# PSUM bank placement and ordering for the last images' projection, transpose and feed-forward stages

A Trainium2 kernel in raw Bass, reviewed for correctness before it was run.

## The reference

~~~python
import numpy as np
import jax
import jax.numpy as jnp
def _softmax(x, axis=-1):
    return jax.nn.softmax(x, axis=axis)
def _gelu(x):
    return jax.nn.gelu(x, approximate=True)
def _silu(x):
    return jax.nn.silu(x)
def _sigmoid(x):
    return jax.nn.sigmoid(x)
def _layernorm(x, axis=-1, eps=1e-05):
    m = jnp.mean(x, axis=axis, keepdims=True)
    v = jnp.var(x, axis=axis, keepdims=True)
    return (x - m) / jnp.sqrt(v + eps)
def _scatter_add(tgt, idx, src, axis=0):
    return tgt.at[idx].add(src)
def _segment_sum(src, seg, n):
    return jax.ops.segment_sum(src, seg, n)
kernel_name = 'mk_vit_tower_d1_tok_img1024_r4_cdf952'
def setup_inputs(seed: int=0):
    np.random.seed(seed)
    _w = jnp.asarray
    def _rec_inputs():
        import jax
        import jax.numpy as jnp
        _rk = jax.random.key(seed)
        x = jax.random.uniform(jax.random.fold_in(_rk, 1), (16, 3, 256, 256), jnp.float32, 0.0, 1)
        return x
    x = _rec_inputs()
    def _L0_tok_setup():
        import jax, jax.numpy as jnp
        import numpy as np
        _GRAY_W = (0.2989, 0.587, 0.114)
        key = jax.random.key(seed)
        x = jax.random.uniform(key, (32, 3, 256, 256), dtype=jnp.float32)
        sx = jnp.array([[-3.0, 0.0, 3.0], [-10.0, 0.0, 10.0], [-3.0, 0.0, 3.0]], dtype=jnp.float32)
        scharr = jnp.stack([sx, sx.T])[:, None, :, :]
        return {'x': x, 'scharr': scharr}
    _L0_tok_all = _L0_tok_setup()
    _L0_tok_in = {k: v for k, v in _L0_tok_all.items() if k in ('scharr',)}
    del _L0_tok_all
    def _L0_attn_setup():
        import math
        import jax, jax.numpy as jnp
        import numpy as np
        D_MODEL = 256
        N_HEADS = 16
        D_K = D_MODEL // N_HEADS
        D_C = 64
        B, S = (2, 512)
        key = jax.random.key(seed)
        ks = jax.random.split(key, 7)
        sd = lambda fan_in: 1.0 / math.sqrt(fan_in)
        return {'x': jax.random.normal(ks[0], (B, S, D_MODEL), dtype=jnp.float32), 'W_dq': jax.random.uniform(ks[1], (D_MODEL, D_C), minval=-sd(D_MODEL), maxval=sd(D_MODEL), dtype=jnp.float32), 'W_uq': jax.random.uniform(ks[2], (D_C, N_HEADS * D_K), minval=-sd(D_C), maxval=sd(D_C), dtype=jnp.float32), 'W_dkv': jax.random.uniform(ks[3], (D_MODEL, D_C), minval=-sd(D_MODEL), maxval=sd(D_MODEL), dtype=jnp.float32), 'W_uk': jax.random.uniform(ks[4], (D_C, N_HEADS * D_K), minval=-sd(D_C), maxval=sd(D_C), dtype=jnp.float32), 'W_uv': jax.random.uniform(ks[5], (D_C, N_HEADS * D_K), minval=-sd(D_C), maxval=sd(D_C), dtype=jnp.float32), 'W_o': jax.random.uniform(ks[6], (N_HEADS * D_K, D_MODEL), minval=-sd(N_HEADS * D_K), maxval=sd(N_HEADS * D_K), dtype=jnp.float32)}
    _L0_attn_all = _L0_attn_setup()
    _L0_attn_in = {k: v for k, v in _L0_attn_all.items() if k in ('W_dq', 'W_uq', 'W_dkv', 'W_uk', 'W_uv', 'W_o')}
    del _L0_attn_all
    def _L0_ffn_setup():
        import jax, jax.numpy as jnp
        import numpy as np
        key = jax.random.key(seed)
        kx, kw = jax.random.split(key)
        x = jax.random.normal(kx, (32, 1024, 256), dtype=jnp.float32)
        weight = jax.random.normal(kw, (256, 256), dtype=jnp.float32) * 0.01
        return {'x': x, 'weight': weight}
    _L0_ffn_all = _L0_ffn_setup()
    _L0_ffn_in = {k: v for k, v in _L0_ffn_all.items() if k in ('weight',)}
    del _L0_ffn_all
    return {'x': x, 'L0_tok_scharr': _L0_tok_in['scharr'], 'L0_attn_W_dq': _L0_attn_in['W_dq'], 'L0_attn_W_uq': _L0_attn_in['W_uq'], 'L0_attn_W_dkv': _L0_attn_in['W_dkv'], 'L0_attn_W_uk': _L0_attn_in['W_uk'], 'L0_attn_W_uv': _L0_attn_in['W_uv'], 'L0_attn_W_o': _L0_attn_in['W_o'], 'L0_ffn_weight': _L0_ffn_in['weight']}
def reference(x, L0_tok_scharr, L0_attn_W_dq, L0_attn_W_uq, L0_attn_W_dkv, L0_attn_W_uk, L0_attn_W_uv, L0_attn_W_o, L0_ffn_weight):
    import jax
    import jax.numpy as jnp
    def _L0_tok_ref(x, scharr):
        import jax, jax.numpy as jnp
        import numpy as np
        _GRAY_W = (0.2989, 0.587, 0.114)
        w = jnp.asarray(_GRAY_W, dtype=x.dtype)
        gray = jnp.einsum('bchw,c->bhw', x, w)[:, None]
        edges = jax.lax.conv_general_dilated(gray, scharr, window_strides=(1, 1), padding='SAME', dimension_numbers=('NCHW', 'OIHW', 'NCHW'))
        abs_edges = jnp.sqrt(jnp.square(edges))
        edge = abs_edges.sum(axis=1) / 2
        return edge
    def _L0_attn_ref(x, W_dq, W_uq, W_dkv, W_uk, W_uv, W_o):
        import math
        import jax, jax.numpy as jnp
        import numpy as np
        D_MODEL = 256
        N_HEADS = 16
        D_K = D_MODEL // N_HEADS
        D_C = 64
        B, S = (2, 512)
        Bx, Sx, _ = x.shape
        c_q = x @ W_dq
        Q = (c_q @ W_uq).reshape(Bx, Sx, N_HEADS, D_K)
        c_kv = x @ W_dkv
        K = (c_kv @ W_uk).reshape(Bx, Sx, N_HEADS, D_K)
        V = (c_kv @ W_uv).reshape(Bx, Sx, N_HEADS, D_K)
        scores = jnp.einsum('bqhd,bkhd->bhqk', Q, K) / math.sqrt(D_K)
        causal = jnp.tril(jnp.ones((Sx, Sx), dtype=bool))
        scores = jnp.where(causal, scores, -jnp.inf)
        attn = jax.nn.softmax(scores, axis=-1)
        out = jnp.einsum('bhqk,bkhd->bqhd', attn, V).reshape(Bx, Sx, N_HEADS * D_K)
        return out @ W_o
    def _L0_ffn_ref(x, weight):
        import jax, jax.numpy as jnp
        import numpy as np
        b_weight = jnp.sign(weight)
        return jnp.einsum('bsi,oi->bso', x, b_weight)
    h = _L0_tok_ref(x, L0_tok_scharr)
    h = h + _L0_attn_ref(_layernorm(h, axis=-1), L0_attn_W_dq, L0_attn_W_uq, L0_attn_W_dkv, L0_attn_W_uk, L0_attn_W_uv, L0_attn_W_o)
    h = h + _L0_ffn_ref(_layernorm(h, axis=-1), L0_ffn_weight)
    return h
_drawn_inputs = setup_inputs
def setup_inputs(seed=0):
    import zlib
    import numpy as np
    out = dict(_drawn_inputs(seed))
    spreads = {}
    factors = {'L0_attn_W_dq': 8.0, 'L0_attn_W_uq': 8.0, 'L0_attn_W_uk': 8.0}
    for name, (base, spread) in spreads.items():
        noise = np.random.default_rng([zlib.crc32(name.encode()), seed]).standard_normal(out[name].shape)
        drawn = base * np.exp(spread * noise) if base else spread * noise
        out[name] = jnp.asarray(drawn.astype(out[name].dtype))
    for name, factor in factors.items():
        out[name] = (out[name] * factor).astype(out[name].dtype)
    return out
~~~

## The kernel before

This version failed with a data race:

~~~text
PsumBankConflict: PSUM bank conflict (core 0): DVE READ(bank) and the earlier PE WRITE(bank) both use PSUM bank 2, partitions 0-31, and nothing orders them: the earlier instruction is PE instruction #2614 and engine DVE is only synchronized with PE instructions through #2612. Two engines may not access one 2048-byte PSUM bank within the same 32-partition quadrant at the same time, reads included and whether or not their bytes overlap (here partitions 0-127 on PE and 0-127 on DVE): the bank is one single-ported RAM per partition and the hardware does not arbitrate. On trn2 the NEFF runs to completion and NRT reports TRAINIUM_NC_ERROR_TYPE_PSUM_COLLISION (NRT_EXEC_COMPLETED_WITH_ERR, code 1004), a colliding read can return corrupted data and a colliding Activation or DVE write is mostly dropped; measured for every pairing of a PE write, an Activation read or write and a DVE read or write in one block, clean across quadrants and across banks. Order the two with a semaphore wait, or put them on different banks. (neuron-cc's scheduler fences such pairs, in a pass concourse does not run; Tile serializes the accesses to each PSUM bank.)
Prior Instruction I-7516 :  PE Matmult out=[dt.float32@bank_set+1280:[[4096, 128], [1, 256]]] in=[dt.float32@w_out_set+256:[[512, 128], [1, 256]], dt.float32@a_t_set+896:[[1024, 128], [1, 128]]] start_tensor_calc=False stop_tensor_calc=True tile_size=(128, 128) tile_position=(0, 0)  update:S[proj_done]++1
[cut]
~~~

Parts that the change does not touch are left out, as marked.

~~~python
import concourse.bass as bass
from concourse import mybir
from contextlib import ExitStack
F32 = mybir.dt.float32
BF16 = mybir.dt.bfloat16
ALU = mybir.AluOpType
ACT = mybir.ActivationFunctionType
AX = mybir.AxisListType
P = 128
IMAGES = 16
CH = 3
S = 256
D = 256
T = S // P
DC = 64
H = 16
DK = D // H
GRAY = (0.2989, 0.587, 0.114)
EPS = 1e-5
TAPS = 3
FILTERS = 2
RB = 32
NB = S // RB
RI = RB + TAPS - 1
KC = TAPS * RI
FOOT = TAPS * RB
ROW_LOADS = TAPS + RI - RB
W2 = D + 2
PARTS = 3
SLOTS = 2 * PARTS
SLOTS_OF_PART = (slice(0, 5, 4), slice(1, 6, 4), slice(2, 4))
PRODUCTS = 6
FROM_Q = ((0, 0), (1, 0), (0, 2))
FROM_K = ((4, 1), (4, 1), (3, 1))
OPERAND_LOADS = len(FROM_Q) + len(FROM_K)
KQ = PRODUCTS * DK
KM = KQ + PARTS
G = 4
NG = H // G
HALF = H // T
VW = 32
NQ = S // VW
MASK = -3.0e38
SCALE = DK ** -0.5
FIRST = -4
LAST = IMAGES + 2
H_RING = 5
V_RING = 4
ST_RING = 3
ON_VECTOR = 2
BY_SCALAR = 5
# ... lines 52 to 60 left out
def build(nc, x, scharr, w_dq, w_uq, w_dkv, w_uk, w_uv, w_o, w_ffn, out):
    gray_dram = nc.dram_tensor("gray_padded", [IMAGES, S + 2, W2], F32, kind="Internal").ap()
    parts_dram = nc.dram_tensor("qk_parts", [IMAGES, SLOTS, T, P, S], BF16, kind="Internal").ap()
    with ExitStack() as ctx:
        def sb(name, shape, dt=F32):
            return ctx.enter_context(nc.sbuf_tensor(name, shape, dt))
        def sem(name):
            return ctx.enter_context(nc.semaphore(name))
# ... lines 69 to 77 left out
        w_v = sb("w_v", [P, D])
        w_out = sb("w_out", [P, T, D])
        w_sign = sb("w_sign", [P, T, D])
        power = sb("power", [P, T])
        taps = sb("taps", [P, FILTERS, TAPS])
        taps_row = sb("taps_row", [FOOT, FILTERS, TAPS, TAPS])
        diag = sb("diag", [P, TAPS, RB])
        zeros = sb("zeros", [IMAGES, W2])
        first = sb("first", [P, 1])
        raw_qk = sb("raw_qk", [P, D])
# ... lines 88 to 93 left out
        edge = sb("edge", [P, T, FILTERS, D])
        h_ring = sb("h_ring", [P, H_RING, T, D])
        stats = sb("stats", [P, T, 6])
        mv = sb("mv", [P, T, 2])
# ... lines 98 to 112 left out
        top_rows = sb("top_rows", [PARTS * HALF, S], BF16)
        probs = sb("probs", [P, NG, G, S + P])
        u = sb("u", [P, T, 2, NQ, VW])
        recip = sb("recip", [P, T, 2, NQ])
        attn = sb("attn", [P, T, NQ, 2, DK])
        a_t = sb("a_t", [P, 2, T, S])
        y = sb("y", [P, 2, T, D])
        stats2 = sb("stats2", [P, T, 6])
# ... lines 121 to 123 left out
        rstd2 = sb("rstd2", [P, T])
        shift2 = sb("shift2", [P, T])
        yn = sb("yn", [P, T, D])
        yn_t = sb("yn_t", [P, T, S])
        z = sb("z", [P, 2, T, D])
        bank = ctx.enter_context(nc.psum_tensor("bank", [P, 8, 512], F32))
        ps_hi = bank[:, 0:2, :].rearrange("p b (h s) -> p (b h) s", s=S)
        ps_edge = bank[:, 0:2, :].rearrange("p t (f w) -> p t f w", f=FILTERS)
        ps_edge2 = bank[:, 3:5, :].rearrange("p t (f w) -> p t f w", f=FILTERS)
        ps_lo = bank[:, 2, :].rearrange("p (h s) -> p h s", s=P)
        ps_k0 = bank[:, 3:5, :].rearrange("p b (h s) -> p (b h) s", s=S)
        ps_k1 = bank[:, 5, :].rearrange("p (h s) -> p h s", s=P)
        ps_mt = bank[:, 5, :].bitcast(BF16)
        ps_o = bank[:, 6, 0:S]
        ps_yt = bank[:, 6, :].rearrange("p (c s) -> p c s", c=T)
        ps_xt = bank[:, 6, :].rearrange("p (c s) -> p c s", c=T)
        ps_c = bank[:, 6, 0:S]
        ps_v = bank[:, 7, :].rearrange("p (t d) -> p t d", t=T)
        ps_z = bank[:, 7, :].rearrange("p (t d) -> p t d", t=T)
        ps_y = bank[:, 7, :].rearrange("p (t d) -> p t d", t=T)
        ps_qk = [bank[:, 7 - i, :].rearrange("p (t s) -> p t s", t=T) for i in range(2)]
        ps_last = bank[:, 2, :].rearrange("p (t d) -> p t d", t=T)
        ps_w = bank[:, 7, :].rearrange("p (c o) -> p c o", c=T)
        taps_in = sem("taps_in")
        taps_ready = sem("taps_ready")
        ones_drawn = sem("ones_drawn")
        ones_in = sem("ones_in")
        ffn_in = sem("ffn_in")
        up_in = sem("up_in")
        weights_in = sem("weights_in")
        cleared = sem("cleared")
        out_in = sem("out_in")
        zeroed = sem("zeroed")
        edges_out = sem("edges_out")
        warmed = sem("warmed")
        drawn = sem("drawn")
        bordered = sem("bordered")
        band_step = sem("band_step")
        band_ready = sem("band_ready")
        compared = sem("compared")
        signed = sem("signed")
        turned = sem("turned")
        up_ready = sem("up_ready")
# ... lines 167 to 205 left out
        lo_done = sem("lo_done")
        max_hi_done = sem("max_hi_done")
        max_lo_done = sem("max_lo_done")
        cut = [sem(f"cut{i}") for i in range(4)]
# ... lines 210 to 240 left out
        def _(sp):
# ... lines 242 to 289 left out
            def store_z(n):
                if n == IMAGES - 1:
                    for t in range(T):
                        sp.wait_ge(z_done if t else top_z_done, n + 1 if t else 1)
                        sp.dma_start(out[n, t * P:(t + 1) * P, :], z[:, n % 2, t, :]).then_inc(z_out[n % 2], 16)
                    return
# ... lines 296 to 307 left out
            def load_outputs():
                sp.dma_start(raw_w[:, :, :], w_ffn.rearrange("(t p) i -> p t i", p=P)).then_inc(ffn_in, 16)
                sp.dma_start(w_out[:, :, :], w_o.rearrange("(t p) n -> p t n", p=P)).then_inc(out_in, 16)
            load_x(0)
            load_taps()
# ... lines 313 to 337 left out
            for i in range(1, LAST + 1):
# ... lines 339 to 355 left out
                if live(i + 4):
                    load_rows(i + 4)
            sp.wait_ge(z_out[0], 16 * IMAGES // 2)
            sp.wait_ge(z_out[1], 16 * (IMAGES // 2 + 1))
        @block.gpsimd
        def _(pool):
# ... lines 362 to 396 left out
            def scale_x(n):
                pool.wait_ge(mv_done, T * (n + 1))
                need(pool, xn_done, T * n)
                pool.tensor_scalar(var[:, :], mv[:, :, 1], EPS, None, ALU.add).then_inc(var_done, 1)
                pool.tensor_scalar(less[:, :], mv[:, :, 0], -1.0, None, ALU.mult).then_inc(less_done, 1)
                pool.wait_ge(var_done, n + 1)
                pool.tensor_tensor(rstd[:, :], var[:, :], power[:, :], ALU.pow).then_inc(rstd_done, 1)
# ... lines 404 to 406 left out
            def scale_y(n):
                pool.wait_ge(mv2_done, T * (n + 1))
                need(pool, yn_done, T * n)
                pool.tensor_scalar(var2[:, :], mv2[:, :, 1], EPS, None, ALU.add).then_inc(var2_done, 1)
                pool.tensor_scalar(less2[:, :], mv2[:, :, 0], -1.0, None, ALU.mult).then_inc(less2_done, 1)
                pool.wait_ge(var2_done, n + 1)
                pool.tensor_tensor(rstd2[:, :], var2[:, :], power[:, :], ALU.pow).then_inc(rstd2_done, 1)
# ... lines 414 to 421 left out
            def cut_max(n, hf):
                k = 2 * n + hf + 1
                half = top[:, :, hf, :, :].rearrange("p t i x -> p t (i x)")
                pool.wait_ge(max_hi_done, NG * n + 2 * hf + 2)
                pool.wait_ge(max_lo_done, NG * n + 2 * hf + 2)
                need(pool, mt_done, k - 1)
                pool.tensor_copy(top_parts[:, :, 0, :], half).then_inc(cut[0], 1)
# ... lines 429 to 494 left out
        def _(act):
# ... lines 496 to 517 left out
            def both_edges(n):
                need(act, h_done, n)
                for t in range(T):
                    act.wait_ge(filters_done, T * n + t + 1)
                    nc.scalar.activation(edge[:, t, :, :], (ps_edge2 if n == 2 else ps_edge)[:, t, :, :], ACT.Abs).then_inc(abs_done, 1)
            def normalize_x(n):
                act.wait_ge(shift_done, n + 1)
                need(act, xt_done, n)
                for t in range(T):
                    nc.scalar.activation(xn[:, t, :], h_ring[:, n % H_RING, t, :], ACT.Identity,
                                         bias=shift[:, t:t + 1], scale=rstd[:, t:t + 1]).then_inc(xn_done, 1)
            def copy_xt(n):
                act.wait_ge(xt_done, n + 1)
                need(act, c_done, n)
                nc.scalar.copy(xn_t[:, :, :], ps_xt).then_inc(xt_copied, 1)
            def copy_c(n):
                act.wait_ge(c_done, n + 1)
                need(act, v_done, n)
                nc.scalar.copy(c_t[:, :], ps_c).then_inc(c_copied, 1)
            def first_part(n):
                need(act, parts_out[n % 2], 2 * 16 * (n // 2))
                need(act, third_out[n % 2], 16 * (n // 2))
                act.wait_ge(qk_done, n + 1)
                for i in (1, 0):
                    nc.scalar.copy(parts[:, n % 2, 4 * i, :, :], ps_qk[i]).then_inc(part0_done, 1)
            def second_part_halves(n):
                for k, i in enumerate((1, 0)):
                    act.wait_ge(rest_done, 2 * n + k + 1)
                    nc.scalar.copy(parts[:, n % 2, 1 + 4 * i, :, :], rest[:, i, :, :]
                                   ).then_inc(part1_done if k else key_part1_done, 1)
            def second_part(n):
                act.wait_ge(rest_done, 2 * (n + 1))
                nc.scalar.copy(parts[:, n % 2, SLOTS_OF_PART[1], :, :], rest[:, :, :, :]).then_inc(part1_done, 1)
            def copy_v(n):
                act.wait_ge(v_done, n + 1)
                act.wait_ge(ones_set, 1)
                need(act, o_done, NG * upto(n - V_RING))
                nc.scalar.copy(v_ring[:, n % V_RING, :, :, 0:DK],
                               ps_v.rearrange("p t (h d) -> p t h d", d=DK)).then_inc(v_copied, 1)
            def copy_max_rows(n, hf):
                act.wait_ge(mt_done, 2 * n + hf + 1)
                need(act, row_in[0], 16 * (n + hf))
                need(act, row_in[1], 16 * n)
                nc.scalar.copy(top_rows[:, :], ps_mt[0:PARTS * HALF, 0:S]).then_inc(mt_copied, 1)
                act.wait_ge(mt_copied, 2 * n + hf + 1)
                act.dma_start(q_st[KQ:KM, n % ST_RING, hf, :, :], top_rows[:, :]).then_inc(row_in[hf], 16)
            def exp_first(n, g):
                at = NG * n + g
                act.wait_ge(k0_done, at + 1)
                need(act, o_done, at - NG + 1)
                nc.scalar.activation(probs[:, g, :, 0:S], ps_k0, ACT.Exp, scale=SCALE).then_inc(exp0_done, 1)
            def exp_second(n, g):
                at = NG * n + g
                act.wait_ge(capped, at + 1)
                nc.scalar.activation(probs[:, g, :, S:S + P], ps_k1, ACT.Exp, scale=SCALE).then_inc(exp1_done, 1)
            def normalize_y(n):
                act.wait_ge(shift2_done, n + 1)
                need(act, yt_done, n)
                for t in range(T):
                    nc.scalar.activation(yn[:, t, :], y[:, n % 2, t, :], ACT.Identity,
                                         bias=shift2[:, t:t + 1], scale=rstd2[:, t:t + 1]).then_inc(yn_done, 1)
            def copy_yt(n):
                act.wait_ge(yt_done, n + 1)
                need(act, ffn_done, n)
                nc.scalar.copy(yn_t[:, :, :], ps_yt).then_inc(yt_copied, 1)
            act.wait_ge(warmed, 1)
            nc.scalar.activation(first[:, :], first[:, :], ACT.Copy)
            act.wait_ge(bordered, 1)
            first_gray(0)
            first_gray(1)
            load_projections()
            set_ones()
            both_edges(0)
            normalize_x(0)
            first_gray(2)
            copy_xt(0)
            copy_c(0)
            first_gray(3)
            first_part(0)
            second_part_halves(0)
            both_edges(1)
            copy_v(0)
            normalize_x(1)
            copy_xt(1)
            copy_c(1)
            first_part(1)
# ... lines 604 to 658 left out
        def _(dve):
# ... lines 660 to 685 left out
            def make_signs():
                dve.wait_ge(ffn_in, 16)
                nc.vector.tensor_scalar(above[:, :, :], raw_w[:, :, :], 0.0, None, ALU.is_gt).then_inc(compared, 1)
                dve.wait_ge(compared, 1)
                nc.vector.scalar_tensor_tensor(signs[:, :, :], raw_w[:, :, :], 0.0, above[:, :, :],
                                               ALU.is_lt, ALU.subtract).then_inc(signed, 1)
            def copy_signs():
                dve.wait_ge(turned, 1)
                nc.vector.tensor_scalar(w_sign[:, :, :], ps_w, -1.0, None, ALU.mult).then_inc(sign_ready, 1)
            def rest_of_gray(n):
                g = gray[:, n % 2, :, 1:D + 1]
# ... lines 697 to 702 left out
            def measure_h(n):
                dve.wait_ge(h_done, n + 1)
                for t in range(T):
                    nc.vector.bn_stats(stats[:, t, :], h_ring[:, n % H_RING, t, :]).then_inc(stats_done, 1)
                need(dve, shift_done, n)
                for t in range(T):
                    dve.wait_ge(stats_done, T * n + t + 1)
                    nc.vector.bn_aggr(mv[:, t, :], stats[:, t, :]).then_inc(mv_done, 1)
            def sum_and_scale(n):
                for t in range(T):
                    dve.wait_ge(abs_done, T * n + t + 1)
                    nc.vector.tensor_tensor(h_ring[:, n % H_RING, t, :], edge[:, t, 0, :], edge[:, t, 1, :],
                                            ALU.add).then_inc(h_done if t else top_h_done, 1)
                    dve.wait_ge(h_done if t else top_h_done, n + 1)
                    nc.vector.bn_stats(stats[:, t, :], h_ring[:, n % H_RING, t, :]).then_inc(stats_done, 1)
                need(dve, xn_done, T * n)
                for t in range(T):
                    dve.wait_ge(stats_done, T * n + t + 1)
                    nc.vector.bn_aggr(mv[:, t, :], stats[:, t, :]).then_inc(mv_done, 1)
                dve.wait_ge(mv_done, T * (n + 1))
                nc.vector.tensor_scalar(var[:, :], mv[:, :, 1], EPS, None, ALU.add).then_inc(var_done, 1)
                dve.wait_ge(rstd_done, n + 1)
                nc.vector.scalar_tensor_tensor(shift[:, :], mv[:, :, 0], -1.0, rstd[:, :],
                                               ALU.mult, ALU.mult).then_inc(shift_done, 1)
            def third_part_halves(n):
                for k, i in enumerate((1, 0)):
                    dve.wait_ge(part1_done if k else key_part1_done, n + 1)
                    nc.vector.tensor_tensor(parts[:, n % 2, 2 + i, :, :], rest[:, i, :, :],
                                            parts[:, n % 2, 1 + 4 * i, :, :], ALU.subtract
                                            ).then_inc(part2_done if k else key_part2_done, 1)
            def rest_of_parts(n):
                need(dve, part2_done, n)
# ... lines 735 to 738 left out
            def max_hi(n, g):
                if g % 2 == 0:
                    need(dve, cut[1], 2 * n - 1 + g // 2)
                dve.wait_ge(hi_done, NG * n + g + 1)
                nc.vector.tensor_reduce(top[:, 1, g // 2, :, g % 2], ps_hi, AX.X, ALU.max,
                                        negate=True).then_inc(max_hi_done, 1)
            def max_lo(n, g):
                dve.wait_ge(lo_done, NG * n + g + 1)
                nc.vector.tensor_reduce(top[:, 0, g // 2, :, g % 2], ps_lo, AX.X, ALU.max,
                                        negate=True).then_inc(max_lo_done, 1)
            def cap(n, g):
                dve.wait_ge(k1_done, NG * n + g + 1)
                nc.vector.tensor_tensor(ps_k1, ps_k1, cap_kq[:, :].unsqueeze(1).to_broadcast([P, G, P]),
                                        ALU.min).then_inc(capped, 1)
            def turn_values(n, g):
                c, x = g // 2, g % 2
                dve.wait_ge(o_done, NG * n + g + 1)
                need(dve, attn_done, T * (n - 1) + c + 1)
                nc.vector.transpose(u[:, c, x, :, :].rearrange("p q d -> p (q d)"), ps_o).then_inc(o_turned, 1)
            def invert(n, c):
                dve.wait_ge(o_turned, NG * n + 2 * c + 2)
                nc.vector.reciprocal(recip[:, c, :, :], u[:, c, :, :, DK]).then_inc(recip_done, 1)
            def turn_attn(n, c):
                dve.wait_ge(attn_done, T * n + c + 1)
                need(dve, proj_done, n - 1)
                nc.vector.transpose(a_t[:, n % 2, c, :],
                                    attn[:, c, :, :, :].rearrange("p q x d -> p (q x d)")).then_inc(at_done, 1)
            def add_y(n):
                if n == IMAGES - 1:
                    dve.wait_ge(yn_done, T * (n - 1))
                    for t in range(T):
                        dve.wait_ge(proj_done if t else top_proj_done, n + 1 if t else 1)
                        nc.vector.tensor_tensor(y[:, n % 2, t, :], ps_last[:, t, :], h_ring[:, n % H_RING, t, :],
                                                ALU.add).then_inc(y_done if t else top_y_done, 1)
                        dve.wait_ge(y_done if t else top_y_done, n + 1 if t else 1)
                        nc.vector.bn_stats(stats2[:, t, :], y[:, n % 2, t, :]).then_inc(stats2_done, 1)
                    return
                dve.wait_ge(proj_done, n + 1)
                need(dve, yn_done, T * (n - 1))
                nc.vector.tensor_tensor(y[:, n % 2, :, :], ps_y, h_ring[:, n % H_RING, :, :],
                                        ALU.add).then_inc(y_done, 1)
            def measure_y(n):
                dve.wait_ge(y_done, n + 1)
                for t in range(T if n < IMAGES - 1 else 0):
                    nc.vector.bn_stats(stats2[:, t, :], y[:, n % 2, t, :]).then_inc(stats2_done, 1)
                need(dve, shift2_done, n)
                for t in range(T):
                    dve.wait_ge(stats2_done, T * n + t + 1)
                    nc.vector.bn_aggr(mv2[:, t, :], stats2[:, t, :]).then_inc(mv2_done, 1)
            def add_z(n):
                need(dve, z_out[n % 2], 16 * (n // 2))
                if n == IMAGES - 1:
                    for t in range(T):
                        dve.wait_ge(ffn_done if t else top_ffn_done, n + 1 if t else 1)
                        nc.vector.tensor_tensor(z[:, n % 2, t, :], ps_z[:, t, :], y[:, n % 2, t, :],
                                                ALU.add).then_inc(z_done if t else top_z_done, 1)
                    return
                dve.wait_ge(ffn_done, n + 1)
                nc.vector.tensor_tensor(z[:, n % 2, :, :], ps_z, y[:, n % 2, :, :], ALU.add).then_inc(z_done, 1)
            nc.vector.memset(first[:, :], 0.0).then_inc(warmed, 1)
            rest_of_gray(0)
            rest_of_gray(1)
            make_band()
            make_up()
            sum_and_scale(0)
            rest_of_gray(2)
            rest_of_gray(3)
            rest_of_parts(0)
            third_part_halves(0)
            sum_and_scale(1)
            rest_of_parts(1)
            third_part_halves(1)
            for i in range(LAST + 1):
                if live(i + 1) and i > 1:
                    rest_of_parts(i + 1)
                if live(i - 1):
# ... lines 815 to 868 left out
                    turn_values(i - 1, 2)
                if live(i):
                    max_hi(i, 3)
                if live(i - 2) and i < LAST - 3:
                    measure_y(i - 2)
                if live(i - 1):
                    turn_attn(i - 1, 0)
                if live(i):
                    max_lo(i, 3)
        @block.tensor
        def _(pe):
            two = G // 2
            def turn(dst, src, done):
                for c in range(T):
                    for t in range(T):
                        last = nc.tensor.transpose(dst[:, c, t * P:(t + 1) * P],
                                                   src[:, t, c * P:(c + 1) * P], ident[:, :])
                last.then_inc(done, 1)
            def product(dst, src_t, w, done, top_done=None):
                for t in range(T):
                    for c in range(T):
                        last = nc.tensor.matmul(dst[:, t, :], src_t[:, c, t * P:(t + 1) * P], w[:, c, :],
                                                start=(c == 0), stop=(c == T - 1))
                    if t == 0 and top_done:
                        last.then_inc(top_done, 1)
                last.then_inc(done, 1)
            def filters(n):
                pe.wait_ge(rows_in[n % 2], ROW_LOADS * 16 * (n // 2 + 1))
                edges = ps_edge2 if n == 2 else ps_edge
                need(pe, max_hi_done, NG * upto(n - 3))
                need(pe, abs_done, T * n)
                for t in range(T):
                    for f in range(FILTERS):
                        for b in range(P // RB):
                            last = nc.tensor.matmul(edges[b * RB:(b + 1) * RB, t, f, :], band[0:KC, f, :],
                                                    rows[0:KC, n % 2, t * (P // RB) + b, :],
                                                    start=True, stop=True)
                    last.then_inc(filters_done, 1)
            def turn_x(n):
                pe.wait_ge(xn_done, T * (n + 1))
                need(pe, o_turned, NG * upto(n - 4) + (1 if live(n - 3) else 0) + (n == 3))
                need(pe, rest_done, 2 * n)
                need(pe, yt_copied, upto(n - 5))
                turn(ps_xt, xn, xt_done)
            def compress(n):
                pe.wait_ge(xt_copied, n + 1)
                need(pe, o_turned, NG * upto(n - 4) + (2 if live(n - 3) else 0))
                for c in range(T):
                    last = nc.tensor.matmul(ps_c, w_c[:, c, :], xn_t[:, c, :], start=(c == 0), stop=(c == T - 1))
                last.then_inc(c_done, 1)
            def expand_qk(n):
                pe.wait_ge(c_copied, n + 1)
                need(pe, o_turned, NG * upto(n - 4) + (3 if live(n - 3) else 0))
                need(pe, v_copied, upto(n - 1))
                need(pe, y_done, upto(n - 4))
                for t in range(T):
                    for i, low in ((0, 0), (1, DC)):
                        last = nc.tensor.matmul(ps_qk[i][:, t, :],
                                                w_qk[low:low + DC, t, :, :].rearrange("p d h -> p (d h)"),
                                                c_t[low:low + DC, :], start=True, stop=True)
                last.then_inc(qk_done, 1)
            def expand_v(n):
                pe.wait_ge(c_copied, n + 1)
                pe.wait_ge(rest_done, 2 * (n + 1))
                for t in range(T):
                    last = nc.tensor.matmul(ps_v[:, t, :], c_t[DC:2 * DC, t * P:(t + 1) * P], w_v[DC:2 * DC, :],
                                            start=True, stop=True)
                last.then_inc(v_done, 1)
            def hi_scores(n, g):
                q = q_st[0:KQ, n % ST_RING, g // 2, :, :]
                k = k_st[0:KQ, n % ST_RING, g // 2, :, :]
                if g % 2 == 0:
                    pe.wait_ge(st_in[n % ST_RING][g // 2], OPERAND_LOADS * 16 * (n // ST_RING + 1))
                need(pe, max_hi_done, NG * n + g)
                if g == 0:
                    need(pe, abs_done, T * upto(n + 2) if n else T * 2)
                for b in range(2):
                    for i in range(b * two, (b + 1) * two):
                        hh = g % 2 + 2 * i
                        nc.tensor.matmul(ps_hi[:, i, :], q[:, hh, P:S], k[:, hh, :],
                                         start=(i == b * two), stop=False, skip_group_check=True)
                    last = nc.tensor.matmul(ps_hi[:, b * two:(b + 1) * two, P:S], ident_bf[:, :],
                                            mask_qk[:, 0:two, :], start=False, stop=True,
                                            skip_group_check=True)
                last.then_inc(hi_done, 1)
            def lo_scores(n, g):
                q = q_st[0:KQ, n % ST_RING, g // 2, :, :]
                k = k_st[0:KQ, n % ST_RING, g // 2, :, :]
                need(pe, max_lo_done, NG * n + g)
                for i in range(G):
                    hh = g % 2 + 2 * i
# ... lines 960 to 963 left out
            def key_scores_first(n, g):
# ... lines 965 to 968 left out
                if n == 0 and g == 0:
                    pe.wait_ge(abs_done, T * 3)
                need(pe, exp0_done, NG * n + g)
                for b in range(2):
                    for i in range(b * two, (b + 1) * two):
                        hh = g % 2 + 2 * i
                        nc.tensor.matmul(ps_k0[:, i, :], k[:, hh, 0:P], q[:, hh, :],
                                         start=(i == b * two), stop=False, skip_group_check=True)
                    last = nc.tensor.matmul(ps_k0[:, b * two:(b + 1) * two, 0:P], ident_bf[:, :],
                                            mask_kq[:, 0:two, :], start=False, stop=True,
                                            skip_group_check=True)
                last.then_inc(k0_done, 1)
            def key_scores_second(n, g):
                q = q_st[0:KM, n % ST_RING, g // 2, :, :]
                k = k_st[0:KM, n % ST_RING, g // 2, :, :]
                need(pe, exp1_done, NG * n + g)
                if g == 1:
                    need(pe, mt_copied, 2 * (n + 1))
                if g == 3:
                    need(pe, mt_copied, 2 * (n + 1) + (1 if live(n + 1) else 0))
                for i in range(G):
                    hh = g % 2 + 2 * i
                    last = nc.tensor.matmul(ps_k1[:, i, :], k[:, hh, P:S], q[:, hh, P:S],
                                            start=True, stop=True)
                last.then_inc(k1_done, 1)
            def values(n, g):
                at = NG * n + g
                if g == 0:
                    pe.wait_ge(v_copied, n + 1)
                pe.wait_ge(exp1_done, at + 1)
                need(pe, o_turned, at)
                if g == 0:
                    need(pe, yt_copied, upto(n - 2))
                if g == 0 and n == 0:
                    pe.wait_ge(rest_done, 2 * 3)
                if g == 1:
                    need(pe, xt_copied, upto(n + 3) if n else 3)
                if g == 2:
                    need(pe, c_copied, upto(n + 3))
                if g == 3:
                    need(pe, rest_done, 2 * upto(n + 3))
                for i in range(G):
                    nc.tensor.matmul(ps_o[i * VW:(i + 1) * VW, :], v_ring[:, n % V_RING, 0, head_of(g, i), :],
                                     probs[:, g, i, 0:S], start=True, stop=False, skip_group_check=True)
                for i in range(G):
                    last = nc.tensor.matmul(ps_o[i * VW:(i + 1) * VW, P:S],
                                            v_ring[:, n % V_RING, 1, head_of(g, i), :],
                                            probs[:, g, i, S:S + P], start=False, stop=True,
                                            skip_group_check=True)
                last.then_inc(o_done, 1)
            def turn_max(n, hf):
                pe.wait_ge(cut[3], 2 * n + hf + 1)
                if hf:
                    need(pe, exp1_done, NG * n + 1)
                else:
                    need(pe, exp1_done, NG * upto(n - 2) + (3 if live(n - 1) else 0))
                need(pe, mt_copied, 2 * n + hf)
                for t in range(T):
                    last = nc.tensor.transpose(ps_mt[0:PARTS * HALF, t * P:(t + 1) * P],
                                               top_parts[:, t, :, :].rearrange("p c h -> p (c h)"),
                                               ident_bf[:, :])
                last.then_inc(mt_done, 1)
            def project(n):
                pe.wait_ge(at_done, T * (n + 1))
                if n == IMAGES - 1:
                    pe.wait_ge(max_lo_done, NG * IMAGES)
                    product(ps_last, a_t[:, n % 2, :, :], w_out, proj_done, top_proj_done)
                    return
                need(pe, z_done, upto(n - 1))
                need(pe, v_copied, upto(n + 3))
                product(ps_y, a_t[:, n % 2, :, :], w_out, proj_done)
            def turn_y(n):
                pe.wait_ge(yn_done, T * (n + 1))
                need(pe, o_turned, NG * upto(n + 1))
                need(pe, rest_done, 2 * upto(n + 4))
                turn(ps_yt, yn, yt_done)
            def feed_forward(n):
                pe.wait_ge(yt_copied, n + 1)
                need(pe, v_copied, upto(n + 4))
                if n >= IMAGES - 2:
                    pe.wait_ge(z_done, n)
                    product(ps_z, yn_t, w_sign, ffn_done, top_ffn_done if n == IMAGES - 1 else None)
                    return
                product(ps_z, yn_t, w_sign, ffn_done)
            def keep_warm(count):
                for _ in range(count):
                    nc.tensor.matmul(bank[:, 5, :], ident_bf[:, :], mask_qk[:, :, :], start=True, stop=True)
            pe.wait_ge(drawn, 2 * TAPS + 5)
            keep_warm(36)
            pe.wait_ge(band_ready, 1)
            for i in range(FIRST, LAST + 1):
                if i == 1:
                    pe.wait_ge(ones_in, ST_RING * 16)
                if live(i - 1):
                    key_scores_first(i - 1, 0)
                    key_scores_second(i - 1, 0)
                if i == 1:
                    turn_x(2)
                if live(i - 2):
                    values(i - 2, 3)
                if live(i):
                    hi_scores(i, 0)
                    lo_scores(i, 0)
                if live(i - 3):
                    turn_y(i - 3)
# ... lines 1074 to 1079 left out
                if i == -1:
                    keep_warm(10)
                if live(i - 1):
                    key_scores_first(i - 1, 1)
                    key_scores_second(i - 1, 1)
                if i == 1:
                    expand_qk(2)
                elif live(i - 1):
                    values(i - 1, 0)
                if live(i):
                    hi_scores(i, 1)
                    lo_scores(i, 1)
                if i == 1:
                    values(0, 0)
                    expand_v(2)
                if i == 0:
                    expand_v(1)
                    filters(2)
                    turn_max(0, 0)
                if live(i + 2) and i not in (0, 1):
                    turn_x(i + 2)
                if i == LAST - 1:
                    keep_warm(6)
                    project(i - 2)
                if live(i - 3):
                    feed_forward(i - 3)
                if i == LAST - 1:
                    keep_warm(14)
                if live(i - 1):
                    key_scores_first(i - 1, 2)
                    key_scores_second(i - 1, 2)
                    values(i - 1, 1)
                if live(i):
                    hi_scores(i, 2)
                    lo_scores(i, 2)
                if i == 1:
                    turn_x(3)
                if i == -2:
                    pe.wait_ge(weights_in, 3 * 16)
                if i == 2:
                    pe.wait_ge(signed, 1)
                    pe.wait_ge(v_copied, 4)
                    turn(ps_w, signs, turned)
                if live(i + 2) and i:
                    compress(i + 2)
                if i == -2:
                    pe.wait_ge(up_ready, 1)
                if live(i) and i:
                    turn_max(i, 0)
# ... lines 1129 to 1144 left out
                if i == -3:
                    keep_warm(10)
_INS = ['x', 'L0_tok_scharr', 'L0_attn_W_dq', 'L0_attn_W_uq', 'L0_attn_W_dkv', 'L0_attn_W_uk',
        'L0_attn_W_uv', 'L0_attn_W_o', 'L0_ffn_weight']
def kernel(**inputs):
# ... lines 1150 to 1155 left out
    for name in _INS:
        a = _np.ascontiguousarray(inputs[name])
        arrays[f"in_{name}"] = a
        args.append(nc.dram_tensor(f"in_{name}", a.shape, _mybir.dt.from_np(a.dtype), kind="ExternalInput").ap())
    out = nc.dram_tensor("out_dram", (IMAGES, S, D), F32, kind="ExternalOutput").ap()
    build(nc, *args, out)
    r = _run(nc, [arrays], core_ids=[0])
    return r.results[0]["out_dram"]
~~~

## The change

The tail of the pipeline handles the last image in two halves, so that VectorE can add one half while TensorE still multiplies the other. The change gives the two halves of the last projection and of the last feed-forward product separate PSUM banks, partly taken from the score banks that are idle by then. It also moves the transposes of the last three normalized images from bank 6 to bank 0, so that they need not wait for the attention-value readers. The warm-up matmul counts around the last projection are trimmed to suit.

~~~diff
--- before.py
+++ after.py
@@ -141,9 +141,11 @@
         ps_v = bank[:, 7, :].rearrange("p (t d) -> p t d", t=T)
         ps_z = bank[:, 7, :].rearrange("p (t d) -> p t d", t=T)
         ps_y = bank[:, 7, :].rearrange("p (t d) -> p t d", t=T)
         ps_qk = [bank[:, 7 - i, :].rearrange("p (t s) -> p t s", t=T) for i in range(2)]
-        ps_last = bank[:, 2, :].rearrange("p (t d) -> p t d", t=T)
+        ps_y_last = (bank[:, 2, 0:D], bank[:, 1, 0:D])
+        ps_z_last = (bank[:, 7, 0:D], bank[:, 1, 0:D])
+        ps_yt_last = bank[:, 0, :].rearrange("p (c s) -> p c s", c=T)
         ps_w = bank[:, 7, :].rearrange("p (c o) -> p c o", c=T)
         taps_in = sem("taps_in")
         taps_ready = sem("taps_ready")
         ones_drawn = sem("ones_drawn")
@@ -578,9 +580,9 @@
                                          bias=shift2[:, t:t + 1], scale=rstd2[:, t:t + 1]).then_inc(yn_done, 1)
             def copy_yt(n):
                 act.wait_ge(yt_done, n + 1)
                 need(act, ffn_done, n)
-                nc.scalar.copy(yn_t[:, :, :], ps_yt).then_inc(yt_copied, 1)
+                nc.scalar.copy(yn_t[:, :, :], ps_yt_last if n >= IMAGES - 3 else ps_yt).then_inc(yt_copied, 1)
             act.wait_ge(warmed, 1)
             nc.scalar.activation(first[:, :], first[:, :], ACT.Copy)
             act.wait_ge(bordered, 1)
             first_gray(0)
@@ -767,9 +769,9 @@
                 if n == IMAGES - 1:
                     dve.wait_ge(yn_done, T * (n - 1))
                     for t in range(T):
                         dve.wait_ge(proj_done if t else top_proj_done, n + 1 if t else 1)
-                        nc.vector.tensor_tensor(y[:, n % 2, t, :], ps_last[:, t, :], h_ring[:, n % H_RING, t, :],
+                        nc.vector.tensor_tensor(y[:, n % 2, t, :], ps_y_last[t], h_ring[:, n % H_RING, t, :],
                                                 ALU.add).then_inc(y_done if t else top_y_done, 1)
                         dve.wait_ge(y_done if t else top_y_done, n + 1 if t else 1)
                         nc.vector.bn_stats(stats2[:, t, :], y[:, n % 2, t, :]).then_inc(stats2_done, 1)
                     return
@@ -789,9 +791,9 @@
                 need(dve, z_out[n % 2], 16 * (n // 2))
                 if n == IMAGES - 1:
                     for t in range(T):
                         dve.wait_ge(ffn_done if t else top_ffn_done, n + 1 if t else 1)
-                        nc.vector.tensor_tensor(z[:, n % 2, t, :], ps_z[:, t, :], y[:, n % 2, t, :],
+                        nc.vector.tensor_tensor(z[:, n % 2, t, :], ps_z_last[t], y[:, n % 2, t, :],
                                                 ALU.add).then_inc(z_done if t else top_z_done, 1)
                     return
                 dve.wait_ge(ffn_done, n + 1)
                 nc.vector.tensor_tensor(z[:, n % 2, :, :], ps_z, y[:, n % 2, :, :], ALU.add).then_inc(z_done, 1)
@@ -886,9 +888,9 @@
                 last.then_inc(done, 1)
             def product(dst, src_t, w, done, top_done=None):
                 for t in range(T):
                     for c in range(T):
-                        last = nc.tensor.matmul(dst[:, t, :], src_t[:, c, t * P:(t + 1) * P], w[:, c, :],
+                        last = nc.tensor.matmul(dst[t], src_t[:, c, t * P:(t + 1) * P], w[:, c, :],
                                                 start=(c == 0), stop=(c == T - 1))
                     if t == 0 and top_done:
                         last.then_inc(top_done, 1)
                 last.then_inc(done, 1)
@@ -1031,26 +1033,33 @@
             def project(n):
                 pe.wait_ge(at_done, T * (n + 1))
                 if n == IMAGES - 1:
                     pe.wait_ge(max_lo_done, NG * IMAGES)
-                    product(ps_last, a_t[:, n % 2, :, :], w_out, proj_done, top_proj_done)
+                    product(ps_y_last, a_t[:, n % 2, :, :], w_out, proj_done, top_proj_done)
                     return
                 need(pe, z_done, upto(n - 1))
                 need(pe, v_copied, upto(n + 3))
-                product(ps_y, a_t[:, n % 2, :, :], w_out, proj_done)
+                product((ps_y[:, 0, :], ps_y[:, 1, :]), a_t[:, n % 2, :, :], w_out, proj_done)
             def turn_y(n):
                 pe.wait_ge(yn_done, T * (n + 1))
+                if n >= IMAGES - 3:
+                    pe.wait_ge(max_hi_done, NG * IMAGES)
+                    pe.wait_ge(yt_copied, n)
+                    turn(ps_yt_last, yn, yt_done)
+                    return
                 need(pe, o_turned, NG * upto(n + 1))
                 need(pe, rest_done, 2 * upto(n + 4))
                 turn(ps_yt, yn, yt_done)
             def feed_forward(n):
                 pe.wait_ge(yt_copied, n + 1)
                 need(pe, v_copied, upto(n + 4))
                 if n >= IMAGES - 2:
                     pe.wait_ge(z_done, n)
-                    product(ps_z, yn_t, w_sign, ffn_done, top_ffn_done if n == IMAGES - 1 else None)
+                if n == IMAGES - 1:
+                    pe.wait_ge(y_done, n + 1)
+                    product(ps_z_last, yn_t, w_sign, ffn_done, top_ffn_done)
                     return
-                product(ps_z, yn_t, w_sign, ffn_done)
+                product((ps_z[:, 0, :], ps_z[:, 1, :]), yn_t, w_sign, ffn_done)
             def keep_warm(count):
                 for _ in range(count):
                     nc.tensor.matmul(bank[:, 5, :], ident_bf[:, :], mask_qk[:, :, :], start=True, stop=True)
             pe.wait_ge(drawn, 2 * TAPS + 5)
@@ -1098,14 +1107,14 @@
                     turn_max(0, 0)
                 if live(i + 2) and i not in (0, 1):
                     turn_x(i + 2)
                 if i == LAST - 1:
-                    keep_warm(6)
+                    keep_warm(5)
                     project(i - 2)
                 if live(i - 3):
                     feed_forward(i - 3)
                 if i == LAST - 1:
-                    keep_warm(14)
+                    keep_warm(8)
                 if live(i - 1):
                     key_scores_first(i - 1, 2)
                     key_scores_second(i - 1, 2)
                     values(i - 1, 1)
~~~

## The check

The check is the build for the chip, then a run in the instruction-level simulator with its race detector on. The run must end, and the outputs must be finite and agree with the reference within bounds. The ways it can end:

A. it passes
B. a data race: two accesses to the same memory (SBUF, PSUM or DRAM) that nothing orders, a PSUM bank conflict among them
C. a semaphore race: a wait that different increments can meet, or an increment or clear that is not ordered with a wait and can change what the wait sees
D. deadlock or hang: instructions wait on each other for ever, whether the build finds the cycle, the simulator stops, or the run times out
E. NaN or inf turns up in an output or on the way
F. wrong values: finite, but they differ from the reference by more than the check allows
G. a read of memory that was never written or still holds another tile's data, or an access out of bounds
H. the build refuses the kernel: no space, an operand or instruction that the hardware rules do not allow, or a check of the builder such as low-precision accumulation
I. the chip stops the program with an error

## The review, before the run

The reported race was VectorE reading half 0 of `ps_last` in bank 2 while TensorE wrote half 1 there. The Trainium skill's PSUM page says such a pair collides per bank and quadrant even on disjoint columns, so only separate banks or a wait can cure it. `upto` and `need` lie in omitted lines. They are read here as a clamped image count and a wait skipped at zero.

**Last projection.** `ps_y_last` is bank 2 for t=0 and bank 1 for t=1. VectorE now reads bank 2 on `top_proj_done` while TensorE writes bank 1.
- Bank 2's earlier readers are closed by `pe.wait_ge(max_lo_done, NG * IMAGES)`, which is 64.
- Bank 1's last reader is `max_hi(15, 3)`. TensorE already waited for `max_hi_done` 64 in `turn_y(13)` at i=16, and `project(15)` runs at i=17.
- The ScalarE edge reads of banks 0 and 1 are covered by the `abs_done` wait in `hi_scores(n, 0)`, which reaches 32 at n=13.

**Last feed-forward.** `ps_z_last` is bank 7, then bank 1.
- Bank 7 was last read by `add_z(14)`. `pe.wait_ge(z_done, n)` with n=15 needs 15 increments, and images 0 to 14 give exactly 15.
- Bank 1 was last read by the second half of `add_y(15)`. `pe.wait_ge(y_done, n + 1)` needs 16: 15 whole images plus that half. The first half increments `top_y_done`, so it cannot stand in.
- While VectorE reads bank 7 on `top_ffn_done`, TensorE writes bank 1 only. No later TensorE work touches either bank.

**Feed-forward of image 14.** It now falls through to the ordinary `product` after `z_done` 14. `add_y(14)`'s read of bank 7 is ordered through measurement, scaling, `yn_done` and `turn_y(14)`. `ffn_done` still totals 16.

**Transposes in bank 0.** `turn_y` and `copy_yt` use the same condition, `n >= IMAGES - 3`, so writer and reader agree for images 13, 14 and 15. The write waits for `max_hi_done` 64, and reuse waits for `yt_copied` n. For n=14 that is the copy of image 13, the previous content of bank 0. The ScalarE copy waits for `yt_done` n+1, and nothing else writes bank 0 meanwhile.

**Deadlock.** The riskiest new wait is `max_hi_done` 64 at i=16. `hi_scores(15, 3)` should fall at i=15, although its call is in omitted lines. `max_hi(15, 3)` is in VectorE's iteration 15. The old code waited at the same place for `o_turned` 60, which includes `turn_values(14, 3)`. VectorE can reach that only after `max_hi(15, 3)`, so the new wait is no stronger. `yt_copied` 14 and 15 are already implied by `feed_forward(13)` and `feed_forward(14)`. `y_done` 16 is implied by `yt_copied` 16.

**Dropped waits.** `o_turned` and `rest_done` protected bank 6, which these transposes no longer use. `values` still waits for `o_turned` itself, and `project(15)` waits for `at_done` 32. `values(15, 0)` still gets `yt_copied` 14.

**Shapes and groups.** `dst[t]` now indexes a tuple, and every visible caller passes one. Each element is `[P, 256]` within one bank. Each half starts with `start=(c == 0)`, and no other group opens in its bank before `stop`. The fp32 transposes match the fp32 bank. Each VectorE add has one PSUM input.

**Warm-up.** `keep_warm` writes bank 5. `values(15, 3)` has already waited for `exp1_done` 64 at i=17, which also covers `cap`. The counts 5 and 8 affect timing only.

**Buffers.** `y[:, 1]` is rewritten by `add_y(15)` after `yn_done` 28. `add_z(13)` precedes it through `project(14)`'s `z_done` 14. The arithmetic is unchanged.

The place of least trust is bank 1, used by scores, projection and feed-forward in turn. Both handovers have an explicit wait. The remaining doubt is in the omitted loop lines and in values that the earlier race kept from being checked.

Chances: A 0.88, B 0.05, C 0.01, D 0.02, E 0.005, F 0.02, G 0.005, H 0.01, I 0.00.

Forecast: A

## The result

The version passed the check. It also gave the right result on a Trainium2 chip.

## Why

The failing run pins the starting point. The printed write goes to `bank_set+1280`, which is 2 × 512 + 256: bank 2, second half. Its stationary operand is `a_t_set+896`, or 512 + 256 + 128: odd image slot, c=1, t=1. So it is the last matmul of the last projection. VectorE had been released by `top_proj_done` and was reading the first half of the same bank. Disjoint columns did not help, because the rule is per bank and quadrant.

**Projection halves.** `ps_y_last = (bank[:, 2, 0:D], bank[:, 1, 0:D])` removes the shared bank. While VectorE reads bank 2, TensorE writes bank 1. Keeping the early release with both halves in one bank is the version that raced.

**Feed-forward halves.** The old code had the same shape in bank 7: `top_ffn_done` released VectorE while TensorE still wrote the other half. `ps_z_last` splits it over banks 7 and 1. Splitting the projection alone would have left this overlap. Such a version was not run.

**Bank 0 for the late transposes.** The first is `turn_y(13)`, in trip i=16, since it is called as `turn_y(i - 3)`. Bank 0 was last read by `max_hi(15, 3)`. The line `pe.wait_ge(max_hi_done, NG * IMAGES)` asks for 64, which that reduction supplies. A wait built like the old one, `NG * upto(n + 1)`, would give 60 for n=13 and cover the images through 14, leaving four reductions of image 15 uncovered by that line. Not run.

**Writer and reader of that bank.** `turn_y` and `copy_yt` both test `n >= IMAGES - 3`. Had one used `IMAGES - 2`, image 13 would have been transposed into one bank and copied from another.

**Bank 1, used three times.** The projection may write it because `max_hi_done` 64 was already waited for in trip 16. `max_lo_done` 64 points the same way, since `max_lo(i, 3)` follows `max_hi(i, 3)` on VectorE. The feed-forward may write it after `pe.wait_ge(y_done, n + 1)`, which needs 16. Images 0 to 14 give 15, and the second half of image 15 gives the last. The first half increments `top_y_done`, so it cannot satisfy this wait early.

**Bank 7 for image 15.** `pe.wait_ge(z_done, n)` needs 15, which only `add_z(14)` completes. A value one lower would not by itself have covered that read.

**`product`.** With `dst[t]`, the destination must be a sequence of halves. The other callers pass `(ps_y[:, 0, :], ps_y[:, 1, :])` and the same for `ps_z`. Passing `ps_y` whole would have made `dst[t]` select a partition instead of a half.

**Counts.** Image 14 falls through to the ordinary `product`, so `ffn_done` still rises once per image to 16.

Some of the new waits repeat an order that already exists. `feed_forward(13)` waits for `yt_copied` 14 before `turn_y(14)` does, and `yt_copied` 16 comes after the whole of `add_y(15)`. No run shown removes one of these new waits, so the evidence does not say which are needed. Parts of the VectorE and TensorE loops, and the bodies of `need` and `upto`, are cut, so the trips of some calls are inferred. The effect of the smaller `keep_warm` counts on time is not shown.

## On a chip

The chip run is reported to give the right result, so nothing is open for that run. The Trainium skill's page "PSUM — Partial Sum Buffer" says that colliding accesses can return wrong data when they overlap in time, so the claim that the accesses are ordered at every timing rests on the race detector and the waits in the code, not on one clean chip run.

## The review in hindsight

The forecast was right. The deciding step was to read the earlier failure as a rule about whole banks, "so only separate banks or a wait can cure it", and then to apply it to both split stages, the projection and the feed-forward.

The counts carried the rest: 64 for `max_hi_done`, 15 for `z_done`, 16 for `y_done`, with the note that "The first half increments `top_y_done`, so it cannot stand in."

The deadlock step compared the new `max_hi_done` wait with the old `o_turned` wait of 60 in the same place. It leaned on the place of `turn_values(14, 3)`, which is in cut lines, and the passing run agrees with it. There is no real flaw in the route to the answer.

## What to carry to other kernels

When a consumer is released after the first half of a product, put the two halves in different PSUM banks; disjoint columns of one bank still collide. After fixing one such place, look for the same early release elsewhere, as in the feed-forward here. For each borrowed bank, name its last reader on each engine and check that the wait's number includes that reader's increment, and check that the writer and the reader choose the bank by the same condition.
